# A change to a kernel

A Trainium2 kernel in raw Bass. Each change is traced through the code before it is run; then its result is given, and at the end why.

## The inputs

From the reference program:

~~~python
kernel_name = 'mk_conv_preact_d4_conv_nchw512_r2_dc5b54'
~~~

The reference program's inputs, by name, type and shape:

~~~text
x: float32 [32, 256, 28, 28]
L0_conv_gate_w: float32 [8, 256]
L0_conv_gate_b: float32 [8]
L0_conv_expert_w: float32 [8, 256, 256]
L1_conv_dw_w: float32 [256, 1, 3, 3]
L1_conv_dw_b: float32 [256]
L1_conv_bn1_g: float32 [256]
L1_conv_bn1_b: float32 [256]
L1_conv_bn1_m: float32 [256]
L1_conv_bn1_v: float32 [256]
L1_conv_pw_w: float32 [256, 256, 1, 1]
L1_conv_pw_b: float32 [256]
L1_conv_bn2_g: float32 [256]
L1_conv_bn2_b: float32 [256]
L1_conv_bn2_m: float32 [256]
L1_conv_bn2_v: float32 [256]
L2_conv_Wqkv: float32 [256, 768]
L2_conv_bqkv: float32 [768]
L2_conv_Wln: float32 [256, 256]
L2_conv_bln: float32 [256]
~~~

## The kernel

This version passes the check below. Parts that the changes do not touch are left out, as marked.

~~~python
from contextlib import ExitStack
import concourse.bass as bass
from concourse import mybir
ALU = mybir.AluOpType
ACT = mybir.ActivationFunctionType
F32 = mybir.dt.float32
F32R = mybir.dt.float32r
BF16 = mybir.dt.bfloat16
AX = mybir.AxisListType
P = 128
IMAGES = 32
C = 256
J = C // P
H = W = 28
HW = H * W
HALF = HW // 2
EXPERTS = 8
GROUP = C // 32
TAPS = 9
PH, PW = H + 2, W + 2
TOK = 112
M = HW // TOK
BOX_STEPS = 4
STRIPS = 4
SUB = P // STRIPS
PACKED = EXPERTS // STRIPS
GATE_STEPS = 15
XW = HW + 2
UNROLL = 2
STAGES = 7
PARAMS = ["dw_b", "pw_b", "b_ln", "b_v", "bn1_g", "bn1_b", "bn1_m", "bn1_v", "bn2_g", "bn2_b", "bn2_m", "bn2_v"]
GN_EPS = 1e-5
BN_EPS = 1e-5
DW_BELOW = 3.999999761581421
PW_BELOW = 0.0009999999310821295
DIV_EPS = 1e-7
NORM_EPS = 1e-12
GN_SQ, GN_VAR, GN_R, GN_DONE = 1, 2, 3, 4
class Image:
    def __init__(self, pair, offset):
        self.pair, self.offset = pair, offset
    def __sub__(self, n):
        return Image(self.pair, self.offset - n)
    def __add__(self, n):
        return Image(self.pair, self.offset + n)
    def times(self, per, more=0):
        if self.pair is None:
            return per * self.offset + more
        return self.pair * (per * UNROLL) + (per * self.offset + more)
    @property
    def odd(self):
        return self.offset % 2
    @property
    def active(self):
        return self.pair is not None or 0 <= self.offset < IMAGES
    @property
    def first(self):
        return self.pair is None and self.offset == 0
    @property
    def started(self):
        return self.pair is not None or self.offset >= 0
class Count:
    def __init__(self, sem, per=1):
        self.sem, self.per = sem, per
    def at(self, image, count=None):
        return image.times(self.per, self.per if count is None else count)
class DmaCount:
    def __init__(self, sems):
        self.sems = sems
    def of(self, image):
        return self.sems[image.odd]
    def at(self, image):
        turn = 16 * (image.offset // 2 + 1)
        return turn if image.pair is None else image.pair * 16 + turn
def build(nc, x, gate_wT, gate_b, expert_rows, mix_pattern, dw_w, channel_params, pw_wT, w_qk, b_qk, w_vT, w_ln, group_mean, ident, out):
    with ExitStack() as ctx:
        def sb(name, shape, dt=F32):
            return ctx.enter_context(nc.sbuf_tensor(name, shape, dt))
        def sem(name):
            return ctx.enter_context(nc.semaphore(name))
        def sig(name, per=1):
            return Count(sem(name), per)
# ... lines 83 to 93 left out
        gmean = sb("gmean", [P, P])
        idn = sb("idn", [P, P])
        ones = sb("ones", [P, P])
        zeros = sb("zeros", [P, 1])
        ones16 = sb("ones16", [P, TOK], BF16)
        bqk16 = sb("bqk16", [P, 2 * C], BF16)
        bn_scale = sb("bn_scale", [P, 2, J])
        bn_shift = sb("bn_shift", [P, 2, J])
        bn_tmp = sb("bn_tmp", [P, 2, J])
        qk_mean = sb("qk_mean", [P, J, 2])
        bqk_mean = sb("bqk_mean", [1, 2])
        b_out = sb("b_out", [P, J])
        bv_ln = sb("bv_ln", [P, C])
        x0 = sb("x0", [P, 2, J, XW])
        mixed = sb("mixed", [P, J * C])
        mix_w = sb("mix_w", [P, PACKED, SUB])
        x1 = sb("x1", [P, 2, J, HW])
        xpad = sb("xpad", [P, J, PH, PW])
        h = sb("h", [P, 2, J, HW])
        pw_masked = sb("pw_masked", [P, J, C])
        x2 = sb("x2", [P, 2, J, HW])
        xn2 = sb("xn2", [P, J, HW])
        xn2_parts = sb("xn2_parts", [P, 2, J, HW], F32R)
        q2 = sb("q2", [TOK, M, C])
        k2 = sb("k2", [TOK, M, C])
# ... lines 119 to 144 left out
        excess = sb("excess", [P, EXPERTS])
        support = sb("support", [P, 2, EXPERTS])
        tau = sb("tau", [P, 4])
        gate = sb("gate", [P, EXPERTS])
        gate_own = sb("gate_own", [P, PACKED])
        below = sb("below", [P, 2])
        over = sb("over", [P, 2, J, HW], BF16)
        h_over = sb("h_over", [P, J])
        hmask = sb("hmask", [P, J])
        y_over = sb("y_over", [P, J])
        ymask = sb("ymask", [P, J])
        qk_sum = sb("qk_sum", [TOK, 2, M])
        qk_eps = sb("qk_eps", [TOK, 2, M])
        qk_rec = sb("qk_rec", [TOK, 2, M])
        k_rec2 = sb("k_rec2", [TOK, M])
        q_nsq = sb("q_nsq", [TOK, M])
        q_norm = sb("q_norm", [TOK, M])
        q_alpha = sb("q_alpha", [TOK, 3, M])
        k_norm = sb("k_norm", [P, J])
        k_inv = sb("k_inv", [P, 2, J])
        k_rows = sb("k_rows", [P, 2, C])
        conv_ps = ctx.enter_context(nc.psum_tensor("conv_ps", [P, 4, 512], F32))
        tile_ps = ctx.enter_context(nc.psum_tensor("tile_ps", [P, 3, 512], F32))
        small_ps = ctx.enter_context(nc.psum_tensor("small_ps", [P, 512], F32))
        held = {name: sem(f"held_{name}") for name in ("dve", "pool", "sp")}
        def hold(eng, name):
            eng.sem_inc(held[name], 1)
        gate_loaded = sem("gate_loaded")
        w_loaded = sem("w_loaded")
        experts_loaded = sem("experts_loaded")
        setup_dve = sem("setup_dve")
        setup_act = sem("setup_act")
        setup_pe = sem("setup_pe")
# ... lines 178 to 184 left out
        gn_read = sig("gn_read")
# ... lines 186 to 211 left out
        q4_ready = sig("q4_ready", M)
        q_root = sig("q_root")
        alpha_step = sig("alpha_step", 3)
        qa_ready = sig("qa_ready", M)
        k4_ready = sig("k4_ready")
        xT_mm = sig("xT_mm", 4)
        xT_ready = sig("xT_ready", M)
        kx_mm = sig("kx_mm")
        kx_hi = sig("kx_hi")
        kx_lo = sig("kx_lo")
        ksum_mm = sig("ksum_mm")
        ksum_read = sig("ksum_read")
        knorm_mm = sig("knorm_mm")
        knorm_read = sig("knorm_read")
        kinv_step = sig("kinv_step", 2)
        attn_w_mm = sig("attn_w_mm")
        attn_hi = sig("attn_hi", J)
        attn_lo = sig("attn_lo", J)
        qT_mm = sig("qT_mm", 4)
        qT_hi = sig("qT_hi", 4)
        qT_lo = sig("qT_lo", 4)
        value_mm = sig("value_mm", J)
        attn_mm = sig("attn_mm", J)
        x3_ready = sig("x3_ready", J)
        x3pad_ready = sig("x3pad_ready", J)
# ... lines 237 to 239 left out
        out_dram = out.rearrange("b (j p) h w -> b p j (h w)", p=P)
        def half(j):
            return slice(j * P, (j + 1) * P)
        def split(tile):
            return tile.rearrange("p (a n) -> p a n", a=2)
        def box_operands(n):
            inner = x3pad[:, :, 1:1 + H, 1:1 + W]
            sums = row_sums[:, :, 1:1 + H, :]
            return [(sums, x3pad[:, :, 1:1 + H, 0:W], inner),
                    (sums, sums, x3pad[:, :, 1:1 + H, 2:2 + W]),
                    (inner, row_sums[:, :, 0:H, :], sums),
                    (inner, inner, row_sums[:, :, 2:2 + H, :])][n]
        def conv_banks(j):
            return conv_ps[:, 2 * j:2 * j + 2, 0:HALF]
        def run(eng, step):
            first, last = 8, IMAGES - 2
            for t in range(-1, first):
                step(Image(None, t))
            with eng.Fori(first // UNROLL, last // UNROLL) as pair:
                for u in range(UNROLL):
                    step(Image(pair, u))
            for t in range(last, IMAGES + STAGES - 2):
                step(Image(None, t))
        PAIRS = [[2 * b, 2 * b + 1] if 2 * b + 1 < M else [2 * b] for b in range(4)]
        QUADS = [(j, ms) for j in range(J) for ms in ([0, 1, 2, 3], [4, 5, 6])]
        TAP_TURNS = [(j, n) for n in range(TAPS) for j in range(J)]
# ... lines 266 to 282 left out
        GATE_LOADED, LOADED, EXPERTS_LOADED = 16 * len(gate_loads), 16 * len(loads), 16 * PACKED * STRIPS
        @block.sync
        def _(sp):
            sp.dma_start(x0[:, 0, :, 0:HW], x_dram[0]).then_inc(x_loaded.sems[0], 16)
            for dst, src in gate_loads:
                sp.dma_start(dst, src).then_inc(gate_loaded, 16)
            for dst, src in loads:
                sp.dma_start(dst, src).then_inc(w_loaded, 16)
            for g in range(PACKED):
                for s in range(STRIPS):
                    sp.dma_start(expert_sb[:, g, s, :], expert_rows[:, g, s, :]).then_inc(experts_loaded, 16)
            def step(t):
                Z, F = t + 1, t - 5
                if Z.active and (Z.pair is not None or Z.offset > 0):
                    if (Z - 2).active:
                        sp.wait_ge(x1_ready.sem, x1_ready.at(Z - 2))
                        hold(sp, "sp")
                    sp.dma_start(x0[:, Z.odd, :, 0:HW], x_dram[Z.times(1)]).then_inc(x_loaded.of(Z), 16)
                if F.active:
                    sp.wait_ge(x4_ready.sem, x4_ready.at(F))
                    sp.dma_start(out_dram[F.times(1)], x3[:, F.odd]).then_inc(stored.of(F), 16)
# ... lines 304 to 307 left out
        def _(pe):
            def setup():
                pe.wait_ge(w_loaded, LOADED)
                for i in range(J):
                    for d in range(J):
                        mm = nc.tensor.matmul(tile_ps[:, 0, i * C:(i + 1) * C], wvT_sb[:, d, half(i)],
                                              wln_sb[:, d, :], start=(d == 0), stop=(d == J - 1))
                mm.then_inc(setup_pe, 1)
                for o in range(J):
                    for d in range(J):
                        mm = nc.tensor.matmul(tile_ps[:, 1, o:o + 1], wln_sb[:, d, half(o)], bv_col[:, d:d + 1],
                                              start=(d == 0), stop=(d == J - 1))
                for d in range(J):
                    mm = nc.tensor.matmul(tile_ps[:, 2, 0:C], bv_col[:, d:d + 1].to_broadcast([P, P]), wln_sb[:, d, :],
                                          start=(d == 0), stop=(d == J - 1))
                mm.then_inc(setup_pe, 1)
            def setup_done():
                pe.wait_ge(setup_dve, SETUP_DVE)
                pe.wait_ge(bias_moved, 48)
            pe.wait_ge(gate_loaded, GATE_LOADED)
            pe.wait_ge(setup_pool, SETUP_POOL)
            def wait_free(*readers):
                for img, count, k in readers:
                    if img.active:
                        pe.wait_ge(count.sem, count.at(img, k))
                        return
            def group_means(Z, A, C_, E):
                if A.active:
                    pe.wait_ge(gate_step.sem, gate_step.at(A, 4))
                elif A.started:
                    pe.wait_ge(gn_read.sem, gn_read.at(A))
                if Z.active:
                    pe.wait_ge(gn_sums[0].sem, gn_sums[0].at(Z))
                for img, layer, made in ((A, 1, x1_ready), (C_, 2, x2_ready), (E, 3, x3_ready)):
                    if img.active:
                        pe.wait_ge(made.sem, made.at(img))
                        pe.wait_ge(gn_sums[layer].sem, gn_sums[layer].at(img))
                nc.tensor.matmul(small_ps[:, 0:16], gmean[:], gn_in[:].rearrange("p l n -> p (l n)"), start=True,
                                 stop=True).then_inc(gn_mm.sem, 1)
            def gate_logits(A):
                pe.wait_ge(gn_read.sem, gn_read.at(A))
                pe.wait_ge(gate_step.sem, gate_step.at(A, 3))
                for j in range(J):
                    mm = nc.tensor.matmul(small_ps[:, 0:EXPERTS], ones[:], gate_in[:, j, :], start=(j == 0),
                                          stop=(j == J - 1))
                mm.then_inc(gate_mm.sem, 1)
            def conv_tile(j, parts, first=True, last=True):
                for i, (wt, act) in enumerate(parts):
                    for a in range(2):
                        mm = nc.tensor.matmul(conv_ps[:, 2 * j + a, 0:HALF], wt[:, half(j)],
                                              act[:, a * HALF:(a + 1) * HALF],
                                              start=(first and i == 0), stop=(last and i == len(parts) - 1),
                                              skip_group_check=True)
                return mm
            def by_parts(wt, act):
                return [(wt[:, u, i, :], act[:, v, i, :]) for i in range(J) for u, v in ((0, 0), (0, 1), (1, 0))]
            def q_to_channels(E, banks):
                pe.wait_ge(qa_ready.sem, qa_ready.at(E))
                before = [[], [(E, knorm_read, 1)], [(E, qT_lo, 1)], [(E, qT_lo, 2)]]
                for n in banks:
                    j, ms = QUADS[n]
                    wait_free(*before[n])
                    for s, m in enumerate(ms):
                        mm = nc.tensor.transpose(tile_ps[:, QT_BANK[n], s * TOK:(s + 1) * TOK], q2[:, m, half(j)],
                                                 idn[0:TOK, 0:TOK])
                    mm.then_inc(qT_mm.sem, 1)
            def to_tokens(b, bank, source):
                for s, m in enumerate(PAIRS[b]):
                    for i in range(J):
                        mm = nc.tensor.transpose(tile_ps[0:TOK, bank, s * C + i * P:s * C + (i + 1) * P],
                                                 source[:, i, m * TOK:(m + 1) * TOK], idn[:])
                return mm
            def key_sums(D):
                pe.wait_ge(rec_step.sem, rec_step.at(D))
                pe.wait_ge(k4_ready.sem, k4_ready.at(D))
                pe.wait_ge(xT_ready.sem, xT_ready.at(D))
                for n in range(2 * M):
                    m, strip = n % M, n % STRIPS
                    weight, keys, cols = (qk_rec[:, 1, m:m + 1], k2, slice(0, C)) if n < M else (k_rec2[:, m:m + 1], k4, slice(C, 2 * C))
                    mm = nc.tensor.matmul(tile_ps[strip * SUB:(strip + 1) * SUB, KSUM_BANK, cols],
                                          weight.to_broadcast([TOK, SUB]), keys[:, m, :], start=(m < STRIPS),
                                          stop=(m + STRIPS >= M), skip_group_check=True)
                mm.then_inc(ksum_mm.sem, 1)
            def key_norms(E):
                pe.wait_ge(ksum_read.sem, ksum_read.at(E))
                for c in range(J):
                    mm = nc.tensor.matmul(tile_ps[:, KSUM_BANK, c:c + 1], k_rows[:, 1, half(c)], ones[:, 0:1], start=True,
                                          stop=True, skip_group_check=True)
                mm.then_inc(knorm_mm.sem, 1)
            def attention_weights(E):
                pe.wait_ge(kx_lo.sem, kx_lo.at(E))
                pe.wait_ge(ksum_read.sem, ksum_read.at(E))
                for c in range(J):
                    dst = tile_ps[:, ATTN_BANK, c * C:(c + 1) * C]
                    nc.tensor.matmul(dst, k_rows[:, 0, half(c)], bv_ln[:], start=True, stop=False)
                    for i in range(J):
                        for u, v in ((0, 0), (0, 1), (1, 0)):
                            mm = nc.tensor.matmul(dst, kx_parts[:, u, i, half(c)], w_out[:, v, i, :], start=False,
                                                  stop=(i == J - 1 and u == 1))
                mm.then_inc(attn_w_mm.sem, 1)
            def value_out(B, D, E, F, j):
                wait_free((B, x1_ready, j + 1), (D, y_ready, j + 1), (F, x3_ready, j + 1))
                conv_tile(j, by_parts(w_out, xn2_parts), last=False).then_inc(value_mm.sem, 1)
            def attention_out(E, j):
                pe.wait_ge(attn_lo.sem, attn_lo.at(E))
                pe.wait_ge(qT_lo.sem, qT_lo.at(E))
                conv_tile(j, by_parts(attn_parts, qT_parts), first=False).then_inc(attn_mm.sem, 1)
            def pointwise(C_, halves):
                pe.wait_ge(h_ready.sem, h_ready.at(C_))
                pe.wait_ge(pw_masked_ready.sem, pw_masked_ready.at(C_))
                for j in halves:
                    wait_free((C_ - 2, x3_ready, j + 1), (C_ + 1, x1_ready, j + 1))
                    conv_tile(j, [(pw_masked[:, i, :], h[:, C_.odd, i, :]) for i in range(J)]).then_inc(pw_mm.sem, 1)
            def queries_keys(D):
# ... lines 422 to 424 left out
                for m in range(M):
                    wait_free(*before[m])
                    bank = tile_ps[0:TOK, QK_BANK[m], :]
                    nc.tensor.matmul(bank, ones16[:], bqk16[:], start=True, stop=False)
                    for i in range(J):
                        for u, v in ((0, 0), (0, 1), (1, 0)):
                            mm = nc.tensor.matmul(bank, xn2_parts[:, u, i, m * TOK:(m + 1) * TOK], wqk[:, v, i, :],
                                                  start=False, stop=(i == J - 1 and u == 1))
                    mm.then_inc(qk_mm.sem, 1)
            def x2_to_tokens(D, banks):
                pe.wait_ge(xn2_ready.sem, xn2_ready.at(D))
                before = [[(D, k2_ready, 5)], [(D, k2_ready, 6)], [(D, k2_ready, 7)], [(D, xT_ready, 2)]]
                for b in banks:
                    wait_free(*before[b])
                    to_tokens(b, XT_BANK[b], xn2).then_inc(xT_mm.sem, 1)
            def mix_experts(A):
                pe.wait_ge(experts_loaded, EXPERTS_LOADED)
                pe.wait_ge(gate_step.sem, gate_step.at(A))
                for g in range(PACKED):
                    for s in range(STRIPS):
                        mm = nc.tensor.matmul(small_ps[s * SUB:(s + 1) * SUB, :], mix_w[:, g, :], expert_sb[:, g, s, :],
                                              start=(g == 0), stop=(g == PACKED - 1), skip_group_check=True)
                mm.then_inc(mix_mm.sem, 1)
            def mixed_conv(A):
                pe.wait_ge(mean_column.sem, mean_column.at(A))
                pe.wait_ge(mixed_ready.sem, mixed_ready.at(A))
                for j in range(J):
                    wait_free((A - 2, y_ready, j + 1), (A - 1, x1_ready, j + 1))
                    for i in range(J):
                        for a in range(2):
                            more = a
                            mm = nc.tensor.matmul(conv_ps[:, 2 * j + a, 0:HALF + more],
                                                  mixed[:, i * C + j * P:i * C + (j + 1) * P],
                                                  x0[:, A.odd, i, a * HALF:(a + 1) * HALF + more],
                                                  start=(i == 0), stop=(i == J - 1), skip_group_check=True)
                    mm.then_inc(conv0_mm.sem, 1)
            def keys_x(D):
                pe.wait_ge(k2_ready.sem, k2_ready.at(D))
                pe.wait_ge(xT_ready.sem, xT_ready.at(D))
                for i in range(J):
                    for m in range(M):
                        mm = nc.tensor.matmul(tile_ps[:, KX_BANK, i * C:(i + 1) * C], xT[:, m, half(i)], k2[:, m, :],
                                              start=(m == 0), stop=(m == M - 1))
                mm.then_inc(kx_mm.sem, 1)
            def step(t):
                Z, A, B, C_, D, E, F = (t + 1 - n for n in range(STAGES))
                if E.active:
                    value_out(B, D, E, F, 0)
                    key_norms(E)
                    q_to_channels(E, range(2))
                    attention_weights(E)
                    q_to_channels(E, range(2, 4))
                    value_out(B, D, E, F, 1)
                if A.active:
                    gate_logits(A)
                if t.first:
                    setup()
                if E.active:
                    attention_out(E, 0)
                    attention_out(E, 1)
                if A.active:
                    mix_experts(A)
                if D.active:
                    queries_keys(D)
                if C_.active:
                    pointwise(C_, range(1))
                if D.active:
# ... lines 492 to 507 left out
        def _(dve):
            setup = [0]
            def did(ins):
                ins.then_inc(setup_dve, 1)
                setup[0] += 1
                dve.wait_ge(setup_dve, setup[0])
            def parts_of(dst, source):
                did(nc.vector.tensor_copy(dst[:, 0], source))
                did(nc.vector.tensor_tensor(dst[:, 1], source, dst[:, 0].bitcast(F32), ALU.subtract))
            dve.wait_ge(gate_loaded, GATE_LOADED)
            def setup_weights():
# ... lines 519 to 526 left out
                for s in range(2):
# ... lines 528 to 530 left out
                    did(nc.vector.tensor_scalar(bqk_row[:, cols], bqk_row[:, cols], bqk_mean[:, s:s + 1], None,
                                                ALU.subtract))
                did(nc.vector.tensor_copy(bqk_parts[:, 0, :], bqk_row))
                did(nc.vector.tensor_tensor(bqk_rest[:, 0, :], bqk_row, bqk_parts[:, 0, :], ALU.subtract))
                did(nc.vector.tensor_copy(bqk_parts[:, 1, :], bqk_rest[:, 0, :]))
                did(nc.vector.tensor_tensor(bqk_rest[:, 1, :], bqk_rest[:, 0, :], bqk_parts[:, 1, :], ALU.subtract))
                did(nc.vector.tensor_copy(bqk_parts[:, 2, :], bqk_rest[:, 1, :]))
                for n, (bn, bias) in enumerate(((bn1_sb, dwb_sb), (bn2_sb, pwb_sb))):
                    did(nc.vector.tensor_scalar(bn_tmp[:, n, :], bn[:, 3, :], BN_EPS, None, ALU.add))
                dve.wait_ge(setup_act, 1)
                for n, (bn, bias) in enumerate(((bn1_sb, dwb_sb), (bn2_sb, pwb_sb))):
                    did(nc.vector.reciprocal(bn_scale[:, n, :], bn_shift[:, n, :]))
                    did(nc.vector.tensor_tensor(bn_scale[:, n, :], bn_scale[:, n, :], bn[:, 0, :], ALU.mult))
                    did(nc.vector.tensor_tensor(bn_tmp[:, n, :], bias, bn[:, 2, :], ALU.subtract))
                    did(nc.vector.tensor_tensor(bn_tmp[:, n, :], bn_tmp[:, n, :], bn_scale[:, n, :], ALU.mult))
                    did(nc.vector.tensor_tensor(bn_shift[:, n, :], bn_tmp[:, n, :], bn[:, 1, :], ALU.add))
                parts_of(wqk, wqk_raw)
                dve.wait_ge(setup_pe, 2)
                parts_of(w_out, tile_ps[:, 0, :].rearrange("p (i c) -> p i c", i=J))
                did(nc.vector.tensor_tensor(b_out[:], tile_ps[:, 1, 0:J], bln_sb, ALU.add))
                did(nc.vector.tensor_scalar(bv_ln[:], tile_ps[:, 2, 0:C], 1.0 / SUB, None, ALU.mult))
                assert setup[0] == SETUP_DVE
            def variances(A):
                dve.wait_ge(gn_mm.sem, gn_mm.at(A))
                nc.vector.tensor_copy(gn_avg[:].rearrange("p l n -> p (l n)"), small_ps[:, 0:16]
                                      ).then_inc(gn_read.sem, 1)
                dve.wait_ge(gn_read.sem, gn_read.at(A))
                mean, mean_sq = gn_avg[:, :, 0:2], gn_avg[:, :, 2:4]
                nc.vector.tensor_tensor(gn_sq[:], mean, mean, ALU.mult).then_inc(gn.sem, 1)
                dve.wait_ge(gn.sem, gn.at(A, GN_SQ))
                nc.vector.scalar_tensor_tensor(gn_var[:], mean_sq, GN_EPS, gn_sq[:], ALU.add,
                                               ALU.subtract).then_inc(gn.sem, 1)
            def scales_shifts(A):
                dve.wait_ge(gn_sqrt.sem, gn_sqrt.at(A))
                nc.vector.reciprocal(gn_r[:], gn_sd[:]).then_inc(gn.sem, 1)
                dve.wait_ge(gn.sem, gn.at(A, GN_R))
                nc.vector.scalar_tensor_tensor(gn_s[:], gn_avg[:, :, 0:2], -1.0, gn_r[:], ALU.mult,
                                               ALU.mult).then_inc(gn.sem, 1)
            def gate_logits(A):
                s = gate_step
                dve.wait_ge(gn.sem, gn.at(A))
                nc.vector.scalar_tensor_tensor(pooled[:, 0, :], gn_in[:, 0, 0:2], 1.0 / HW, gn_r[:, 0, :], ALU.mult,
                                               ALU.mult).then_inc(s.sem, 1)
                dve.wait_ge(s.sem, s.at(A, 1))
                nc.vector.tensor_tensor(pooled[:, 1, :], pooled[:, 0, :], gn_s[:, 0, :], ALU.add).then_inc(s.sem, 1)
                dve.wait_ge(s.sem, s.at(A, 2))
                nc.vector.tensor_tensor(gate_in[:], gate_w_sb[:],
                                        pooled[:, 1, :].unsqueeze(2).to_broadcast([P, J, EXPERTS]),
                                        ALU.mult).then_inc(s.sem, 1)
            def sparsemax(A):
                s = gate_step
                dve.wait_ge(gate_mm.sem, gate_mm.at(A))
                nc.vector.tensor_tensor(z[:], small_ps[:, 0:EXPERTS], gate_b_sb[:], ALU.add).then_inc(s.sem, 1)
                dve.wait_ge(s.sem, s.at(A, 4))
                nc.vector.tensor_tensor(zz[:, 0], z[:].unsqueeze(1).to_broadcast([P, EXPERTS, EXPERTS]),
                                        z[:].unsqueeze(2).to_broadcast([P, EXPERTS, EXPERTS]),
                                        ALU.subtract).then_inc(s.sem, 1)
                dve.wait_ge(s.sem, s.at(A, 5))
                nc.vector.tensor_scalar(zz[:, 1], zz[:, 0], 0.0, None, ALU.max).then_inc(s.sem, 1)
# ... lines 590 to 593 left out
                nc.vector.scalar_tensor_tensor(support[:, 1, :], excess[:], 1.0, z[:], ALU.is_lt,
                                               ALU.mult).then_inc(s.sem, 1)
                dve.wait_ge(s.sem, s.at(A, 9))
                nc.vector.tensor_reduce(tau[:, 0:2], support[:], AX.X, ALU.add).then_inc(s.sem, 1)
# ... lines 598 to 600 left out
                nc.vector.scalar_tensor_tensor(tau[:, 3:4], tau[:, 1:2], 1.0, tau[:, 2:3], ALU.subtract,
                                               ALU.mult).then_inc(s.sem, 1)
                dve.wait_ge(s.sem, s.at(A, 12))
                nc.vector.scalar_tensor_tensor(gate[:], z[:], tau[:, 3:4], mix_const[:, 0:EXPERTS], ALU.subtract,
                                               ALU.mult).then_inc(s.sem, 1)
                dve.wait_ge(s.sem, s.at(A, 13))
                nc.vector.tensor_reduce(gate_own[:], gate[:].rearrange("p (g k) -> p g k", g=PACKED), AX.X,
# ... lines 608 to 612 left out
                nc.vector.scalar_tensor_tensor(mix_w[:], gate_own[:].unsqueeze(2).to_broadcast([P, PACKED, SUB]), zeros[:],
                                               mix_const[:, EXPERTS:].unsqueeze(1).to_broadcast([P, PACKED, SUB]),
                                               ALU.max, ALU.mult).then_inc(s.sem, 1)
            def depthwise(B, turns):
                for j, tap in TAP_TURNS[turns]:
# ... lines 618 to 631 left out
            def h_mask(C_):
                dve.wait_ge(h_over_sum.sem, h_over_sum.at(C_))
                if (C_ - 1).active:
                    dve.wait_ge(pw_masked_ready.sem, pw_masked_ready.at(C_ - 1))
                nc.vector.tensor_scalar(hmask[:], h_over[:], 0.0, None, ALU.is_gt).then_inc(hmask_step.sem, 1)
            def make_x2(C_):
                dve.wait_ge(y_ready.sem, y_ready.at(C_))
                dve.wait_ge(y_over_sum.sem, y_over_sum.at(C_))
                nc.vector.tensor_scalar(ymask[:], y_over[:], 0.0, None, ALU.is_gt).then_inc(ymask_step.sem, 1)
                dve.wait_ge(ymask_step.sem, ymask_step.at(C_))
                for j in range(J):
                    y = x2[:, C_.odd, j, :]
                    nc.vector.scalar_tensor_tensor(y, y, ymask[:, j:j + 1], x1[:, C_.odd, j, :], ALU.mult, ALU.add,
                                                   accum_out=gn_in[:, 2, j:j + 1]).then_inc(x2_ready.sem, 1)
            def make_x1(A):
                if (A - 2).active:
                    dve.wait_ge(x2_ready.sem, x2_ready.at(A - 2))
                for j in range(J):
                    dve.wait_ge(conv0_mm.sem, conv0_mm.at(A, j + 1))
                    shift = conv_ps[:, 2 * j + 1, HALF:HALF + 1]
                    nc.vector.scalar_tensor_tensor(split(x1[:, A.odd, j, :]), conv_banks(j), shift,
                                                   split(x0[:, A.odd, j, 0:HW]), ALU.subtract, ALU.add,
                                                   accum_out=gn_in[:, 1, j:j + 1]).then_inc(x1_ready.sem, 1)
            def make_x3(E):
                if (E - 2).active:
                    dve.wait_ge(stored.of(E - 2), stored.at(E - 2))
                for j in range(J):
                    dve.wait_ge(attn_mm.sem, attn_mm.at(E, j + 1))
                    nc.vector.scalar_tensor_tensor(split(x3[:, E.odd, j, :]), conv_banks(j), b_out[:, j:j + 1],
                                                   split(x2[:, E.odd, j, :]), ALU.add, ALU.add,
                                                   accum_out=gn_in[:, 3, j:j + 1]).then_inc(x3_ready.sem, 1)
            def box_sums(F, steps):
                for n in steps:
                    if n == 0:
                        dve.wait_ge(x3pad_ready.sem, x3pad_ready.at(F))
                        dve.wait_ge(setup_pool, SETUP_POOL)
                    else:
                        dve.wait_ge(box_step.sem, box_step.at(F, n))
                    dst, a, b = box_operands(n)
                    nc.vector.tensor_tensor(dst, a, b, ALU.add).then_inc(box_step.sem, 1)
            def make_x4(F):
                dve.wait_ge(box_step.sem, box_step.at(F))
                for j in range(J):
                    x4 = x3[:, F.odd, j, :].rearrange("p (h w) -> p h w", w=W)
                    nc.vector.scalar_tensor_tensor(x4, x3pad[:, j, 1:1 + H, 1:1 + W], 1.0 / TAPS, x4, ALU.mult,
                                                   ALU.add).then_inc(x4_ready.sem, 1)
            def q_low(E, quads):
                for n in quads:
                    j, ms = QUADS[n]
                    cols = slice(ms[0] * TOK, (ms[-1] + 1) * TOK)
                    dve.wait_ge(qT_hi.sem, qT_hi.at(E, n + 1))
                    nc.vector.tensor_tensor(qT_parts[:, 1, j, cols], tile_ps[:, QT_BANK[n], 0:len(ms) * TOK],
                                            qT_parts[:, 0, j, cols].bitcast(F32), ALU.subtract).then_inc(qT_lo.sem, 1)
            def key_norms(E):
                dve.wait_ge(knorm_read.sem, knorm_read.at(E))
                nc.vector.tensor_scalar(k_inv[:, 0, :], k_norm[:], NORM_EPS, None, ALU.max).then_inc(kinv_step.sem, 1)
                dve.wait_ge(kinv_step.sem, kinv_step.at(E, 1))
                nc.vector.reciprocal(k_inv[:, 1, :], k_inv[:, 0, :]).then_inc(kinv_step.sem, 1)
            def attention_weights_low(E):
                dve.wait_ge(attn_hi.sem, attn_hi.at(E))
                for c in range(J):
                    nc.vector.scalar_tensor_tensor(attn_parts[:, 1, c, :], tile_ps[:, ATTN_BANK, c * C:(c + 1) * C],
                                                   k_inv[:, 1, c:c + 1], attn_parts[:, 0, c, :].bitcast(F32),
                                                   ALU.mult, ALU.subtract).then_inc(attn_lo.sem, 1)
            def x2_low(D):
                for j in range(J):
                    dve.wait_ge(xn2_hi.sem, xn2_hi.at(D, j + 1))
                    nc.vector.tensor_tensor(xn2_parts[:, 1, j, :], xn2[:, j, :], xn2_parts[:, 0, j, :].bitcast(F32),
                                            ALU.subtract).then_inc(xn2_lo.sem, 1)
            def reciprocal_sums(D):
                dve.wait_ge(k2_ready.sem, k2_ready.at(D))
                nc.vector.tensor_scalar(qk_eps[:], qk_sum[:], DIV_EPS, None, ALU.add).then_inc(rec_step.sem, 1)
                dve.wait_ge(rec_step.sem, rec_step.at(D, 1))
                if (D - 1).active:
                    dve.wait_ge(ksum_mm.sem, ksum_mm.at(D - 1))
                nc.vector.reciprocal(qk_rec[:], qk_eps[:]).then_inc(rec_step.sem, 1)
                dve.wait_ge(rec_step.sem, rec_step.at(D, 2))
                nc.vector.tensor_tensor(k_rec2[:], qk_rec[:, 1, :], qk_rec[:, 1, :], ALU.mult).then_inc(rec_step.sem, 1)
            def q_scales(D):
                dve.wait_ge(q_root.sem, q_root.at(D))
                nc.vector.tensor_scalar(q_alpha[:, 0, :], q_norm[:], NORM_EPS, None, ALU.max).then_inc(alpha_step.sem, 1)
                dve.wait_ge(alpha_step.sem, alpha_step.at(D, 1))
                nc.vector.reciprocal(q_alpha[:, 1, :], q_alpha[:, 0, :]).then_inc(alpha_step.sem, 1)
                dve.wait_ge(alpha_step.sem, alpha_step.at(D, 2))
                nc.vector.scalar_tensor_tensor(q_alpha[:, 2, :], q_alpha[:, 1, :], float(HW) ** -0.5, qk_rec[:, 0, :],
                                               ALU.mult, ALU.mult).then_inc(alpha_step.sem, 1)
            def kx_low(E):
                dve.wait_ge(kx_hi.sem, kx_hi.at(E))
                nc.vector.tensor_tensor(kx_parts[:, 1], tile_ps[:, KX_BANK, :].rearrange("p (i c) -> p i c", i=J),
                                        kx_parts[:, 0].bitcast(F32), ALU.subtract).then_inc(kx_lo.sem, 1)
            def step(t):
                Z, A, B, C_, D, E, F = (t + 1 - n for n in range(STAGES))
                if A.started:
                    variances(A)
                    scales_shifts(A)
                if E.active:
                    kx_low(E)
                if A.active:
                    gate_logits(A)
                if E.active:
                    key_norms(E)
                    q_low(E, range(2))
                if B.active:
                    depthwise(B, slice(0, 1))
                if E.active:
                    attention_weights_low(E)
                    q_low(E, range(2, 4))
                if A.active:
                    sparsemax(A)
# ... lines 741 to 772 left out
        def _(act):
            def setup():
                act.wait_ge(setup_dve, SETUP_BN)
                nc.scalar.activation(bn_shift[:], bn_tmp[:], ACT.Sqrt).then_inc(setup_act, 1)
                for k in range(3):
                    act.dma_start(bqk16[k:k + 1, :], bqk_parts[:, k, :]).then_inc(bias_moved, 16)
            act.wait_ge(setup_pool, SETUP_POOL)
            def junk_free(*writers):
                for img, count in writers:
                    if img.active:
                        act.wait_ge(count.sem, count.at(img))
                        return
            def deviations(A):
                act.wait_ge(gn.sem, gn.at(A, GN_VAR))
                nc.scalar.activation(gn_sd[:], gn_var[:], ACT.Sqrt).then_inc(gn_sqrt.sem, 1)
            def sum_squares(layer, img, source, ready):
                for j in range(J):
                    act.wait_ge(ready.sem, ready.at(img, j + 1))
                    nc.scalar.activation(junk[:, j * HW:(j + 1) * HW], source[:, j, :], ACT.Square,
                                         accum_out=gn_in[:, layer, 2 + j:3 + j]).then_inc(gn_sums[layer].sem, 1)
            def normalise(A, layer, outs, source, signal):
                act.wait_ge(gn.sem, gn.at(A))
                for j in range(J):
                    nc.scalar.activation(outs[j], source[j], ACT.Identity, bias=gn_s[:, layer, j:j + 1],
                                         scale=gn_r[:, layer, j:j + 1]).then_inc(signal.sem, 1)
            def normalise_x2(A, D):
                if (D - 1).active:
                    act.wait_ge(xT_mm.sem, xT_mm.at(D - 1))
                    act.wait_ge(xn2_lo.sem, xn2_lo.at(D - 1))
                normalise(A, 2, [xn2[:, j, :] for j in range(J)], [x2[:, D.odd, j, :] for j in range(J)], xn2_ready)
            def normalise_x3(A, F):
                if (F - 1).active:
                    act.wait_ge(x4_ready.sem, x4_ready.at(F - 1))
                normalise(A, 3, [x3pad[:, j, 1:1 + H, 1:1 + W] for j in range(J)],
                          [x3[:, F.odd, j, :].rearrange("p (h w) -> p h w", w=W) for j in range(J)], x3pad_ready)
            def mean_columns(A):
                act.wait_ge(gn_read.sem, gn_read.at(A))
                nc.scalar.copy(x0[:, A.odd, :, HW], gn_avg[:, 0, 0:2]).then_inc(mean_column.sem, 1)
            def scaled_mix(A):
                act.wait_ge(gn.sem, gn.at(A))
                act.wait_ge(mix_mm.sem, mix_mm.at(A))
                if (A - 1).active:
                    act.wait_ge(conv0_mm.sem, conv0_mm.at(A - 1))
                for i in range(J):
                    nc.scalar.activation(mixed[:, i * C:(i + 1) * C], small_ps[:, i * C:(i + 1) * C], ACT.Identity,
                                         scale=gn_r[:, 0, i:i + 1]).then_inc(mixed_ready.sem, 1)
            def x0_sum(Z, n):
                func, first = ((ACT.Square, 2), (ACT.Identity, 0))[n // J]
# ... lines 821 to 829 left out
            def q_high(E, quads):
                if (E - 1).active:
                    act.wait_ge(attn_mm.sem, attn_mm.at(E - 1))
                for n in quads:
                    j, ms = QUADS[n]
                    act.wait_ge(qT_mm.sem, qT_mm.at(E, n + 1))
                    nc.scalar.copy(qT_parts[:, 0, j, ms[0] * TOK:(ms[-1] + 1) * TOK],
                                   tile_ps[:, QT_BANK[n], 0:len(ms) * TOK]).then_inc(qT_hi.sem, 1)
            def copy_tokens(D, tiles):
                if (D - 1).active:
                    act.wait_ge(kx_mm.sem, kx_mm.at(D - 1))
                act.wait_ge(rec_step.sem, rec_step.at(D, 2))
                for m in tiles:
                    act.wait_ge(xT_mm.sem, xT_mm.at(D, m // 2 + 1))
                    nc.scalar.activation(xT[:, m, :], tile_ps[0:TOK, XT_BANK[m // 2], m % 2 * C:(m % 2 + 1) * C],
                                         ACT.Identity, scale=qk_rec[:, 1, m:m + 1]).then_inc(xT_ready.sem, 1)
            def key_rows(E):
                if (E - 1).active:
                    act.wait_ge(attn_w_mm.sem, attn_w_mm.at(E - 1))
                act.wait_ge(ksum_mm.sem, ksum_mm.at(E))
                nc.scalar.copy(k_rows[:], tile_ps[:, KSUM_BANK, :].rearrange("p (a c) -> p a c", a=2)).then_inc(ksum_read.sem, 1)
            def key_norms(E):
                act.wait_ge(knorm_mm.sem, knorm_mm.at(E))
                nc.scalar.activation(k_norm[:], tile_ps[:, KSUM_BANK, 0:J], ACT.Sqrt, scale=1.0 / SUB).then_inc(knorm_read.sem, 1)
            def fourth_powers(D):
                act.wait_ge(k2_ready.sem, k2_ready.at(D))
                nc.scalar.activation(k4[:], k2[:], ACT.Square).then_inc(k4_ready.sem, 1)
            def attention_weights_high(E):
                act.wait_ge(attn_w_mm.sem, attn_w_mm.at(E))
                act.wait_ge(kinv_step.sem, kinv_step.at(E))
                for c in range(J):
                    nc.scalar.activation(attn_parts[:, 0, c, :], tile_ps[:, ATTN_BANK, c * C:(c + 1) * C],
                                         ACT.Identity, scale=k_inv[:, 1, c:c + 1]).then_inc(attn_hi.sem, 1)
            def x2_high(D):
                act.wait_ge(xn2_ready.sem, xn2_ready.at(D))
                if (D - 1).active:
                    act.wait_ge(value_mm.sem, value_mm.at(D - 1))
                for j in range(J):
                    nc.scalar.copy(xn2_parts[:, 0, j, :], xn2[:, j, :]).then_inc(xn2_hi.sem, 1)
            def relu_h(B, j):
                act.wait_ge(dw_step[j].sem, dw_step[j].at(B))
                nc.scalar.activation(h[:, B.odd, j, :], h[:, B.odd, j, :], ACT.Relu, bias=bn_shift[:, 0, j:j + 1],
                                     scale=bn_scale[:, 0, j:j + 1]).then_inc(h_ready.sem, 1)
            def sum_over_h(B, j):
                if (B - 1).active:
                    act.wait_ge(hmask_step.sem, hmask_step.at(B - 1))
                    act.wait_ge(h_over_sum.sem, h_over_sum.at(B - 1, j + 1))
                act.wait_ge(h_ready.sem, h_ready.at(B, j + 1))
                nc.scalar.activation(over[:, 0, j, :], h[:, B.odd, j, :], ACT.Relu, bias=below[:, 0:1],
                                     accum_out=h_over[:, j:j + 1]).then_inc(h_over_sum.sem, 1)
            def sum_over_y(C_, j):
                if (C_ - 1).active:
                    act.wait_ge(ymask_step.sem, ymask_step.at(C_ - 1))
                    act.wait_ge(y_over_sum.sem, y_over_sum.at(C_ - 1, j + 1))
                act.wait_ge(y_ready.sem, y_ready.at(C_, j + 1))
                nc.scalar.activation(over[:, 1, j, :], x2[:, C_.odd, j, :], ACT.Relu, bias=below[:, 1:2],
                                     accum_out=y_over[:, j:j + 1]).then_inc(y_over_sum.sem, 1)
            def relu_y(C_, j):
                if (C_ - 2).active:
                    act.wait_ge(x3_ready.sem, x3_ready.at(C_ - 2))
                act.wait_ge(pw_mm.sem, pw_mm.at(C_, j + 1))
                nc.scalar.activation(split(x2[:, C_.odd, j, :]), conv_banks(j), ACT.Relu,
                                     bias=bn_shift[:, 1, j:j + 1],
                                     scale=bn_scale[:, 1, j:j + 1]).then_inc(y_ready.sem, 1)
            def square_qk(D, m):
                if m == 0 and (D - 1).active:
# ... lines 896 to 904 left out
            def q_norms(D):
                act.wait_ge(rec_step.sem, rec_step.at(D))
                for m in range(M):
                    nc.scalar.activation(junk[0:TOK, m * C:(m + 1) * C], q2[:, m, :], ACT.Square,
                                         scale=qk_rec[:, 0, m:m + 1],
                                         accum_out=q_nsq[:, m:m + 1]).then_inc(q4_ready.sem, 1)
                act.wait_ge(q4_ready.sem, q4_ready.at(D))
                nc.scalar.activation(q_norm[:], q_nsq[:], ACT.Sqrt).then_inc(q_root.sem, 1)
            def scale_q(D):
                act.wait_ge(alpha_step.sem, alpha_step.at(D))
                for m in range(M):
                    nc.scalar.activation(q2[:, m, :], q2[:, m, :], ACT.Identity,
                                         scale=q_alpha[:, 2, m:m + 1]).then_inc(qa_ready.sem, 1)
            def kx_high(E):
                act.wait_ge(kx_mm.sem, kx_mm.at(E))
                if (E - 1).active:
                    act.wait_ge(attn_w_mm.sem, attn_w_mm.at(E - 1))
                nc.scalar.copy(kx_parts[:, 0], tile_ps[:, KX_BANK, :].rearrange("p (i c) -> p i c", i=J)
                               ).then_inc(kx_hi.sem, 1)
            def step(t):
                Z, A, B, C_, D, E, F = (t + 1 - n for n in range(STAGES))
# ... lines 926 to 981 left out
                if t.first:
                    act.wait_ge(setup_dve, SETUP_DVE)
                if A.active:
                    junk_free((C_, gn_sums[2]), (Z, gn_sums[0]))
# ... lines 986 to 990 left out
        def _(pool):
            nc.gpsimd.memset(ones[:], 1.0).then_inc(setup_pool, 1)
            nc.gpsimd.memset(zeros[:], 0.0).then_inc(setup_pool, 1)
            nc.gpsimd.memset(ones16[:], 1.0).then_inc(setup_pool, 1)
# ... lines 995 to 1013 left out
            def mask_weights(C_):
                if (C_ - 1).active:
                    pool.wait_ge(pw_mm.sem, pw_mm.at(C_ - 1))
                pool.wait_ge(w_loaded, LOADED)
                pool.wait_ge(hmask_step.sem, hmask_step.at(C_))
                hold(pool, "pool")
                for j in range(J):
                    nc.gpsimd.tensor_scalar(pw_masked[:, j, :], pw_sb[:, j, :], hmask[:, j:j + 1], 0.0, ALU.mult,
                                            ALU.add).then_inc(pw_masked_ready.sem, 1)
            def step(t):
                Z, A, B, C_, D, E, F = (t + 1 - n for n in range(STAGES))
                if B.active:
                    normalise_x1(A, B, C_)
                if C_.active:
                    mask_weights(C_)
            run(pool, step)
SETUP_PARTS = 12 + 6 + 5
SETUP_BN = SETUP_PARTS + 2
SETUP_DVE = SETUP_BN + 10 + 2 + 2 + 2
SETUP_POOL = 10
QT_BANK, KSUM_BANK, ATTN_BANK = [0, 2, 0, 2], 2, 1
XT_BANK, QK_BANK, KX_BANK = [2, 1, 0, 2], [0, 2, 1, 0, 2, 1, 0], 1
def kernel(x, L0_conv_gate_w, L0_conv_gate_b, L0_conv_expert_w, L1_conv_dw_w, L1_conv_dw_b, L1_conv_bn1_g,
           L1_conv_bn1_b, L1_conv_bn1_m, L1_conv_bn1_v, L1_conv_pw_w, L1_conv_pw_b, L1_conv_bn2_g, L1_conv_bn2_b,
           L1_conv_bn2_m, L1_conv_bn2_v, L2_conv_Wqkv, L2_conv_bqkv, L2_conv_Wln, L2_conv_bln):
    import numpy as np
    import concourse.bacc as bacc
    from concourse.bass_utils import run_bass_kernel_spmd
    c = np.arange(P)
    group_mean = ((c[:, None] // GROUP) == (c[None, :] // GROUP)).astype(np.float32) / (GROUP * HW)
    per_channel = {
# ... lines 1045 to 1068 left out
    t = {name: nc.dram_tensor(name, a.shape, mybir.dt.from_np(a.dtype), kind="ExternalInput").ap()
         for name, a in arrays.items()}
    out = nc.dram_tensor("out", (IMAGES, C, H, W), F32, kind="ExternalOutput").ap()
# ... lines 1072 to 1075 left out
~~~

## The check

Each version is built for the chip and then run in the instruction-level simulator with its race detector on. The run must end, and the outputs must be finite and agree with the reference within bounds. A version can fail by a data race, a semaphore race, a deadlock, NaN or inf, wrong values, a read of memory that it has not written, or a refusal by the build. The simulator fills memory that was never written with NaN and refuses most reads of bytes that still belong to an earlier tile. The race detector takes semaphore waits and drains, with what follows from them, as order. Queue order serves between TensorE's matmuls and transposes, except in the row-tile case below; on another engine it does not order a compute instruction's write after an earlier compute instruction's read, whatever the distance. It also counts as data races, when nothing orders them, two engines on one PSUM bank and 32-partition quadrant, reads included; two matmuls from different row tiles of one tiling mode into one bank and quadrant; and two Pool instructions in which different Q7 cores both read or both write the same 16 partitions, the cores being counted from each operand's start partition. A wait on an engine's compute instruction covers its earlier compute instructions. Most reads of SBUF or PSUM bytes last written under another tensor's name are refused, padding included.

## Change 1, to the kernel above

~~~diff
--- before.py
+++ after.py
@@ -103,7 +103,7 @@
         qk_mean = sb("qk_mean", [P, J, 2])
         bqk_mean = sb("bqk_mean", [1, 2])
         b_out = sb("b_out", [P, J])
-        bv_ln = sb("bv_ln", [P, C])
+        bv_ln = sb("bv_ln", [P, 2, C], F32R)
         x0 = sb("x0", [P, 2, J, XW])
         mixed = sb("mixed", [P, J * C])
         mix_w = sb("mix_w", [P, PACKED, SUB])
@@ -162,7 +162,8 @@
         q_alpha = sb("q_alpha", [TOK, 3, M])
         k_norm = sb("k_norm", [P, J])
         k_inv = sb("k_inv", [P, 2, J])
-        k_rows = sb("k_rows", [P, 2, C])
+        k_rows = sb("k_rows", [P, C])
+        k_totals = sb("k_totals", [P, 2, C], F32R)
         conv_ps = ctx.enter_context(nc.psum_tensor("conv_ps", [P, 4, 512], F32))
         tile_ps = ctx.enter_context(nc.psum_tensor("tile_ps", [P, 3, 512], F32))
         small_ps = ctx.enter_context(nc.psum_tensor("small_ps", [P, 512], F32))
@@ -221,6 +222,8 @@
         kx_lo = sig("kx_lo")
         ksum_mm = sig("ksum_mm")
         ksum_read = sig("ksum_read")
+        ktotal_hi = sig("ktotal_hi")
+        ktotal_lo = sig("ktotal_lo")
         knorm_mm = sig("knorm_mm")
         knorm_read = sig("knorm_read")
         kinv_step = sig("kinv_step", 2)
@@ -390,16 +393,17 @@
                 mm.then_inc(ksum_mm.sem, 1)
             def key_norms(E):
                 pe.wait_ge(ksum_read.sem, ksum_read.at(E))
+                pe.wait_ge(ktotal_lo.sem, ktotal_lo.at(E))
                 for c in range(J):
-                    mm = nc.tensor.matmul(tile_ps[:, KSUM_BANK, c:c + 1], k_rows[:, 1, half(c)], ones[:, 0:1], start=True,
+                    mm = nc.tensor.matmul(tile_ps[:, KSUM_BANK, c:c + 1], k_rows[:, half(c)], ones[:, 0:1], start=True,
                                           stop=True, skip_group_check=True)
                 mm.then_inc(knorm_mm.sem, 1)
             def attention_weights(E):
                 pe.wait_ge(kx_lo.sem, kx_lo.at(E))
-                pe.wait_ge(ksum_read.sem, ksum_read.at(E))
                 for c in range(J):
                     dst = tile_ps[:, ATTN_BANK, c * C:(c + 1) * C]
-                    nc.tensor.matmul(dst, k_rows[:, 0, half(c)], bv_ln[:], start=True, stop=False)
+                    for u, v in ((0, 0), (0, 1), (1, 0)):
+                        nc.tensor.matmul(dst, k_totals[:, u, half(c)], bv_ln[:, v, :], start=(u == v), stop=False)
                     for i in range(J):
                         for u, v in ((0, 0), (0, 1), (1, 0)):
                             mm = nc.tensor.matmul(dst, kx_parts[:, u, i, half(c)], w_out[:, v, i, :], start=False,
@@ -548,7 +552,9 @@
                 dve.wait_ge(setup_pe, 2)
                 parts_of(w_out, tile_ps[:, 0, :].rearrange("p (i c) -> p i c", i=J))
                 did(nc.vector.tensor_tensor(b_out[:], tile_ps[:, 1, 0:J], bln_sb, ALU.add))
-                did(nc.vector.tensor_scalar(bv_ln[:], tile_ps[:, 2, 0:C], 1.0 / SUB, None, ALU.mult))
+                did(nc.vector.tensor_scalar(bv_ln[:, 0], tile_ps[:, 2, 0:C], 1.0 / SUB, None, ALU.mult))
+                did(nc.vector.scalar_tensor_tensor(bv_ln[:, 1], tile_ps[:, 2, 0:C], 1.0 / SUB, bv_ln[:, 0].bitcast(F32),
+                                                   ALU.mult, ALU.subtract))
                 assert setup[0] == SETUP_DVE
             def variances(A):
                 dve.wait_ge(gn_mm.sem, gn_mm.at(A))
@@ -715,6 +721,10 @@
                 dve.wait_ge(alpha_step.sem, alpha_step.at(D, 2))
                 nc.vector.scalar_tensor_tensor(q_alpha[:, 2, :], q_alpha[:, 1, :], float(HW) ** -0.5, qk_rec[:, 0, :],
                                                ALU.mult, ALU.mult).then_inc(alpha_step.sem, 1)
+            def totals_low(E):
+                dve.wait_ge(ktotal_hi.sem, ktotal_hi.at(E))
+                nc.vector.tensor_tensor(k_totals[:, 1, :], tile_ps[:, KSUM_BANK, 0:C], k_totals[:, 0, :].bitcast(F32),
+                                        ALU.subtract).then_inc(ktotal_lo.sem, 1)
             def kx_low(E):
                 dve.wait_ge(kx_hi.sem, kx_hi.at(E))
                 nc.vector.tensor_tensor(kx_parts[:, 1], tile_ps[:, KX_BANK, :].rearrange("p (i c) -> p i c", i=J),
@@ -723,6 +733,9 @@
                 Z, A, B, C_, D, E, F = (t + 1 - n for n in range(STAGES))
                 if A.started:
                     variances(A)
+                if E.active:
+                    totals_low(E)
+                if A.started:
                     scales_shifts(A)
                 if E.active:
                     kx_low(E)
@@ -847,7 +860,8 @@
                 if (E - 1).active:
                     act.wait_ge(attn_w_mm.sem, attn_w_mm.at(E - 1))
                 act.wait_ge(ksum_mm.sem, ksum_mm.at(E))
-                nc.scalar.copy(k_rows[:], tile_ps[:, KSUM_BANK, :].rearrange("p (a c) -> p a c", a=2)).then_inc(ksum_read.sem, 1)
+                nc.scalar.copy(k_totals[:, 0, :], tile_ps[:, KSUM_BANK, 0:C]).then_inc(ktotal_hi.sem, 1)
+                nc.scalar.copy(k_rows[:], tile_ps[:, KSUM_BANK, C:2 * C]).then_inc(ksum_read.sem, 1)
             def key_norms(E):
                 act.wait_ge(knorm_mm.sem, knorm_mm.at(E))
                 nc.scalar.activation(k_norm[:], tile_ps[:, KSUM_BANK, 0:J], ACT.Sqrt, scale=1.0 / SUB).then_inc(knorm_read.sem, 1)
@@ -1029,7 +1043,7 @@
             run(pool, step)
 SETUP_PARTS = 12 + 6 + 5
 SETUP_BN = SETUP_PARTS + 2
-SETUP_DVE = SETUP_BN + 10 + 2 + 2 + 2
+SETUP_DVE = SETUP_BN + 10 + 2 + 2 + 3
 SETUP_POOL = 10
 QT_BANK, KSUM_BANK, ATTN_BANK = [0, 2, 0, 2], 2, 1
 XT_BANK, QK_BANK, KX_BANK = [2, 1, 0, 2], [0, 2, 1, 0, 2, 1, 0], 1
~~~

### Trace

1. Hunks in order, facts only.
- `bv_ln` goes from `[P, C]` F32 to `[P, 2, C]` F32R: 1 KiB to 2 KiB per partition.
- `k_rows` goes from `[P, 2, C]` to `[P, C]`. `k_totals` `[P, 2, C]` F32R is new. These two add 1 KiB net.
- Semaphores `ktotal_hi` and `ktotal_lo` are new, one increment per image each.
- PE `key_norms` adds a wait on `ktotal_lo` and reads `k_rows[:, half(c)]`.
- PE `attention_weights` drops its `ksum_read` wait and runs three F32R products per `c` into bank 1.
- DVE setup makes `bv_ln` in two instructions from tile bank 2.
- DVE `totals_low` is new. It reads tile bank 2, columns 0:256, and writes `k_totals[:, 1]`.
- DVE `step` calls it between `variances(A)` and `scales_shifts(A)`.
- ACT `key_rows` becomes two copies out of tile bank 2, columns 0:256 and then 256:512, with separate signals.
- `SETUP_DVE` grows by one.

2. Setup. The old count had one `did` for `bv_ln`; now there are two. The last terms read `2 + 2 + 3`: `wqk` 2, `w_out` 2, then `b_out` and the two halves of `bv_ln` 3. The assert holds. The second instruction reads `bv_ln[:, 0].bitcast(F32)`, and `did` puts `dve.wait_ge(setup_dve, setup[0])` after the first, so that read is ordered. It has one PSUM tensor input (bank 2) and one SBUF input, which meets the rule of at most one PSUM tensor. Its value is total/32 minus the rounded high part, the correct low part. The PE's `setup_done` waits for `SETUP_DVE`, though its call site is in omitted lines of `step`.

3. Space. Net growth is 2 KiB per partition. The total cannot be formed, because many allocations are left out.

4. Arithmetic in `attention_weights`. For `c = 0` the pairs are (0,0), (0,1), (1,0), so `start=(u == v)` gives True, False, False. The group opens once and the `kx_parts` products follow with `start=False`; the last has `u == 1` and `i == 1`, so it stops. For `c = 1`, is the opening clear of bank 1 harmful to columns 0:256? Those columns are already complete, and clearing written-bits keeps their data. Both operands of each product are F32R. Products hi·hi + hi·lo + lo·hi approximate the former F32 product closely. Values close.

5. The dropped wait. Does `attention_weights(E)` still follow the writes of `k_totals`? In the PE `step`, `key_norms(E)` comes first with `pe.wait_ge(ktotal_lo.sem, ktotal_lo.at(E))`. DVE's increment of `ktotal_lo` follows its wait on `ktotal_hi`, so both halves are written. The PE stream then reaches `attention_weights(E)`. That closes the dropped wait.

6. Reuse of `k_totals` and `k_rows` on the next image. ACT waits `attn_w_mm.at(E - 1)` before both copies. That PE instruction follows the reads of both halves and the earlier `key_norms` matmuls on the same queue. DVE writes `k_totals[:, 1]` only after `ktotal_hi.at(E)`, which comes behind the same ACT wait. Both buffers close. For the first E, with index 0, the waits are `ktotal_hi >= 1` and `ktotal_lo >= 1`; image 8 uses 9, and image 31 uses 32. Each semaphore has a single incrementing engine.

7. PE overwrite of bank 2. `key_norms(E)` writes columns 0 and 1 of bank 2. The DVE read is finished by `ktotal_lo.at(E)`, and both ACT reads by `ksum_read.at(E)`. The transposes of QUADS 1 into bank 2 wait for `knorm_read`. Closed.

8. Who else touches bank 2 while `totals_low` reads it? The ACT lines are
`nc.scalar.copy(k_totals[:, 0, :], tile_ps[:, KSUM_BANK, 0:C]).then_inc(ktotal_hi.sem, 1)`
`nc.scalar.copy(k_rows[:], tile_ps[:, KSUM_BANK, C:2 * C]).then_inc(ksum_read.sem, 1)`.
The DVE line waits only for `ktotal_hi.at(E)`, the completion of the first copy. For image 0: `ktotal_hi` reaches 1, DVE may start reading bank 2 columns 0:256, and ACT may start reading bank 2 columns 256:512. Both span partitions 0 to 127, so all four quadrants overlap in one 2 KiB bank (512 fp32). The Trainium skill's page on PSUM states that ScalarE reads against VectorE reads in one bank and quadrant collide, disjoint columns included, and that a collision can return wrong data.

9. Is there an order by another route? From the DVE read to ACT copy 2: ACT has no wait between its two copies. From ACT copy 2 to the DVE read: its own signal `ksum_read` is waited for by the PE only, in `key_norms(E)`. The PE passes that point after also requiring `ktotal_lo.at(E)`, so nothing after that point can precede the DVE read. The remaining route is the earlier `gn_mm.at(A)` wait in `variances(A)`, through `gn_sums` increments of ACT. It would help only if ACT ran `key_rows` for this image before the sums feeding that matmul. The ACT call order is in left-out lines of `step`. The function's argument is E, and PE's uses of it stand at the beginning of the step in which the image is E, which points to a call in the same step, after that matmul's sums; this is likely, not printed.

10. Comparison with other split reads. `attention_weights_low` waits `attn_hi.at(E)`, count 2, so both ACT reads of bank 1 are over before DVE reads it. `kx_low` follows a single ACT copy. Quads 0 and 1 lie in banks 0 and 2, so ACT's next quad is in the other bank. The new pair alone lets DVE start after the first of two same-bank ACT reads.

11. Could `totals_low` deadlock? DVE has already emitted `GN_VAR` in `variances(A)`, so ACT `deviations` can go ahead. A cycle would need ACT to wait for `gn.at(A)` or later before `key_rows`; that order is not printed. PE's extra wait sits before `gate_logits(A)`. `key_norms` already depended on ACT's copy, and the DVE work before `totals_low` depends on the previous step's `gn_mm`. No cycle appears in the printed lines.

12. Ranking. Setup count, operands, arithmetic and buffer reuse close. The fault met first is the unordered pair on tile bank 2: ACT's copy of columns 256:512 against DVE's `totals_low` on columns 0:256, first for image 0 in its E stage. Only an unusual hidden placement of `key_rows` could order it. The forecast is a data race by PSUM bank conflict.

Verdict before the run: it fails with a data race (chance of passing: 5 in 100).

### Result

The version failed with a data race.

~~~text
PsumBankConflict: PSUM bank conflict (core 0): DVE READ(tile_ps) and the earlier Activation READ(tile_ps) both use PSUM bank 6, partitions 0-31, and nothing orders them: the earlier instruction is Activation instruction #111 and engine DVE is only synchronized with Activation instructions through #110.
Prior Instruction I-5678 : ACT TensorCopy out=[dt.float32@k_rows_set:[[256, 128], [1, 256]]] in=[dt.float32@tile_ps_set+1280:[[1536, 128], [1, 256]]]  update:S[ksum_read]++1
Current Instruction I-3794 : DVE TensorTensor wait:S[ktotal_hi]>=1 out=[dt.float32r@k_totals_set+256:[[512, 128], [1, 256]]] in=[dt.float32@tile_ps_set+1024:[[1536, 128], [1, 256]], dt.float32@k_totals_set:[[512, 128], [1, 256]]] op=AluOpType.subtract  update:S[ktotal_lo]++1
  Fil
~~~

## Trying a fix

Step 8 found it: bank 6 is `tile_ps` bank 2; Activation #111 (I-5678) is the second copy, while the DVE subtract I-3794 waits only for `ktotal_hi`, covering through #110. `totals_low` must also wait for `ksum_read`. The message is cut at "Fil".

~~~diff
--- before.py
+++ after.py
@@ -724,4 +724,5 @@
             def totals_low(E):
                 dve.wait_ge(ktotal_hi.sem, ktotal_hi.at(E))
+                dve.wait_ge(ksum_read.sem, ksum_read.at(E))
                 nc.vector.tensor_tensor(k_totals[:, 1, :], tile_ps[:, KSUM_BANK, 0:C], k_totals[:, 0, :].bitcast(F32),
                                         ALU.subtract).then_inc(ktotal_lo.sem, 1)
~~~

The DVE read of bank 2 now follows both ACT copies, and the PE still waits for `ktotal_lo` before overwriting the bank. The next `ksum_read` increment lies behind `attn_w_mm`, hence behind this wait. ACT has no wait between its copies, so no new cycle arises. The remaining risk is a fault in later steps or left-out lines that image 0 hid, or values outside the bounds. A pass is likely. Chance of passing: 91 in 100.

The patched version passed the check.

The pass confirms that the wait on `ksum_read` orders the pair and that the rest of change 1, its `F32R` products included, meets the check; the patched version was not run on a chip. The patch cures the fault. It gives up only the overlap of the DVE read with ACT's second copy, which the bank rule forbids. The wait on `ktotal_hi` is now redundant.

## Why change 1 failed

The rule goes by bank and 32-partition quadrant, whatever the columns, and counts reads against reads; the check's own text and the Trainium skill's PSUM page both state it. Before the change, one ACT copy read the whole bank and no `totals_low` existed, so DVE had no read to collide with it. A chip would be harmed too where the reads overlap in time: that page measured ScalarE reads against VectorE reads as raising `PSUM_COLLISION`, with mostly wrong data.

The trace in hindsight. Step 8 decided it and holds. Step 9 left open whether the unprinted place of `key_rows` could order the pair, and its placement in the same step was a guess from left-out lines; the message settles only that no order exists. Step 11's absence of a deadlock also rested on those lines. The first run stopped at the bank conflict and could not settle it; the patched version ran to the end, so none arises with the added wait either.

To carry over. When one engine's single read of a PSUM bank is split into two with separate signals, check that another engine's access to that bank, in a 32-partition quadrant that both touch, is ordered against each of the new reads, even if its columns are disjoint. A wait for the last of them is one way.
